# A change to a kernel

A Trainium2 kernel in raw Bass. Each change is traced through the code before it is run; then its result is given, and at the end why.

## The inputs

From the reference program:

~~~python
kernel_name = 'mk_conv_preact_d4_conv_nchw192_7a8d68'
~~~

The reference program's inputs, by name, type and shape:

~~~text
x: float32 [16, 192, 32, 32]
L0_conv_ln_w: float32 [192]
L0_conv_ln_b: float32 [192]
L0_conv_w_up: float32 [192, 768]
L0_conv_b_up: float32 [768]
L0_conv_conv_k: float32 [384, 4]
L0_conv_conv_b: float32 [384]
L0_conv_w_q: float32 [384, 384]
L0_conv_w_k: float32 [384, 384]
L0_conv_w_i: float32 [1152, 12]
L0_conv_b_i: float32 [12]
L0_conv_w_f: float32 [1152, 12]
L0_conv_b_f: float32 [12]
L0_conv_skip: float32 [384]
L0_conv_mh_w: float32 [384]
L0_conv_mh_b: float32 [384]
L0_conv_w_down: float32 [384, 192]
L0_conv_b_down: float32 [192]
L0_conv_w_lin: float32 [192, 192]
L0_conv_b_lin: float32 [192]
L0_conv_conv2_w: float32 [192, 192, 3, 3]
L0_conv_conv2_b: float32 [192]
L0_conv_bn_g: float32 [192]
L0_conv_bn_b: float32 [192]
L1_conv_preproj_w: float32 [6, 32]
L1_conv_preproj_b: float32 [6]
L1_conv_enc_w: float32 [2, 6, 3]
L1_conv_q_w: float32 [2, 6, 3]
L1_conv_k_w: float32 [2, 6, 3]
L1_conv_q_proj_w: float32 [4, 6]
L1_conv_q_proj_b: float32 [4]
L1_conv_k_proj_w: float32 [4, 6]
L1_conv_k_proj_b: float32 [4]
L1_conv_ln_gamma: float32 [4]
L1_conv_ln_beta: float32 [4]
L1_conv_raw_tau: float32 []
L1_conv_attn_gate: float32 []
L2_conv_w_off: float32 [18, 192, 3, 3]
L2_conv_b_off: float32 [18]
L2_conv_w_def: float32 [192, 1, 3, 3]
L3_conv_w_in: float32 [510, 192, 1, 1]
L3_conv_w_dw: float32 [1020, 1, 3, 3]
L3_conv_fft_w: float32 [510, 1, 1, 2, 2]
L3_conv_w_out: float32 [192, 510, 1, 1]
~~~

## The kernel

This version passes the check below. Parts that the changes do not touch are left out, as marked.

~~~python
import concourse.bass as bass
import concourse.mybir as mybir
from concourse.alu_op_type import AluOpType as AL
from contextlib import ExitStack
import numpy as np
F32 = mybir.dt.float32
BF16 = mybir.dt.bfloat16
I32 = mybir.dt.int32
ACT = mybir.ActivationFunctionType
AX = mybir.AxisListType
MAGIC = 12582912.0
PW = 37
PACE = 1.0
LATE = 0
NE = ("pe", "dve", "act", "pool", "sp")
class Tok:
    __slots__ = ("eng", "used", "sem", "val", "dma")
    def __init__(self, eng, dma=False):
        self.eng, self.used, self.dma = eng, False, dma
        self.sem = self.val = None
class Queues:
    def __init__(self, nc, ctx):
        self.nc, self.ctx = nc, ctx
        self.q = {e: [] for e in NE}
        self.sems = {}
        self.ring = {"sp": 24, "pool": 24, "act": 8}
        self.nd = {"sp": 0, "pool": 0, "act": 0}
        self.last = {}
    def __call__(self, eng, fn, *waits):
        t = Tok(eng)
        self.q[eng].append((fn, self._mark(waits), t))
        return t
    def _mark(self, waits):
        out = []
        for w in waits:
            if w is None:
                continue
            if isinstance(w, (list, tuple)):
                out += self._mark(w)
            else:
                w.used = True
                out.append(w)
        return out
    def dma(self, eng, fn, *waits):
        i = self.nd[eng] % self.ring[eng]
        self.nd[eng] += 1
        t = Tok(eng, True)
        t.used = True
        key = (eng, i)
        prev = self.last.get(key)
        t.sem, t.val = key, (prev.val if prev else 0) + 16
        self.last[key] = t
        self.q[eng].append((fn, self._mark((waits, prev)), t))
        return t
    def fence(self, eng, *waits):
        self.q[eng].append((None, self._mark(waits), Tok(eng)))
    def tail(self):
        out = list(self.last.values())
        for e in NE[:4]:
            for fn, _, t in reversed(self.q[e]):
                if fn is not None and not t.dma:
                    out.append(t)
                    break
        return out
    def number(self):
        for e in NE:
            n = k = 0
            for _, _, t in self.q[e]:
                if t.used and not t.dma:
                    if n == 12000:
                        n, k = 0, k + 1
                    n += 1
                    t.sem, t.val = (e, "c", k), n
        keys = {t.sem for e in NE for _, _, t in self.q[e] if t.sem}
        for key in sorted(keys, key=str):
            self.sems[key] = self.ctx.enter_context(self.nc.semaphore("s_" + "_".join(map(str, key))))
    def play(self, e, eng):
        seen = {}
        for fn, waits, t in self.q[e]:
            need = {}
            for w in waits:
                if w.val > max(seen.get(w.sem, 0), need.get(w.sem, 0)):
                    need[w.sem] = w.val
            for s, v in need.items():
                eng.wait_ge(self.sems[s], v)
                seen[s] = v
            if fn is None:
                continue
            ins = fn(eng)
            if t.used:
                ins.then_inc(self.sems[t.sem], 16 if t.dma else 1)
class Scalar:
    SETS = {ACT.Exp: "natural_log_exp_and_others", ACT.Ln: "natural_log_exp_and_others", ACT.Tanh: "silu_and_others",
            ACT.Sin: "silu_and_others", ACT.Silu: "silu_and_others", ACT.Gelu: "gelu_and_others"}
    def __init__(self, eng):
        self.eng, self.set = eng, None
    def activation(self, out, in_, func, **kw):
        want = self.SETS.get(func, self.set)
        if want != self.set:
            self.set = want
            self.eng.preload_act_table_set(want)
        return self.eng.activation(out, in_, func, **kw)
    def dma_start(self, out, in_):
        return self.eng.dma_start(out, in_)
    def wait_ge(self, sem, val):
        return self.eng.wait_ge(sem, val)
def shape_constants():
    c, t_ = {}, {}
    g = np.zeros((96, 96), np.float32)
    for i in range(96):
        g[i, i // 6 * 6:i // 6 * 6 + 6] = 1 / 6
    c["GA"] = g
    c["ONE"] = np.full((96, 96), 1 / 192, np.float32)
    c["ID"] = np.eye(128, dtype=np.float32)
    es = np.zeros((76, 3, 128), np.float32)
    for h in range(12):
        for part in range(3):
            es[32 * part + h, h // 4, 32 * (h % 4):32 * (h % 4) + 32] = 1
    t_["ES"] = es
    s, t = np.meshgrid(np.arange(128), np.arange(128), indexing="ij")
    t_["MK"] = np.tile(np.where(s <= t, 0, -1e30).astype(np.float32), (1, 4))
    v = np.zeros((128, 5), np.float32)
    v[:, 0], v[:, 1], v[:, 2], v[:, 3] = 1e-5, 1.0, 1e-6, 1e-18
    c["CV"] = v
    return c, {n: t_[n] for n in ("MK", "ES")}
def shape_constants2():
    c = {}
    bits = np.array([[i >> (5 - w) & 1 for w in range(6)] for i in range(64)])
    eps = np.array([[1] + [1 - 2 * (e >> (4 - w) & 1) for w in range(5)] for e in range(32)])
    m = np.zeros((64, 64), np.float32)
    cs, sn = [1, 0, -1, 0], [0, 1, 0, -1]
    for i in range(64):
        for e in range(32):
            k = int((eps[e] * bits[i]).sum()) % 4
            m[i, e], m[i, 32 + e] = cs[k] / 32, sn[k] / 32
    c["QM"] = np.concatenate([m, m], 1)
    p = np.zeros((64, 64), np.float32)
    for i in range(64):
        j = i
        for w in range(6):
            t = (w + 1) % 6
            if j >> (5 - w) & 1:
                j ^= 1 << (5 - t)
        p[j, i] = 1
    c["QP"] = p
    c["QPT"] = p.T.copy()
    c["QB"] = np.tile(bits[:, None, :].astype(np.float32), (1, 6, 1))
    zs = 1.0 - 2.0 * bits
    c["QZ"] = np.concatenate([zs, zs]).T.astype(np.float32)
    ph = np.zeros((128, 3, 2, 128), np.float32)
    for half in range(2):
        for h in range(6):
            o, r = 64 * (h % 2), 64 * half
            for e in range(32):
                ph[r + 6 * h:r + 6 * h + 6, h // 2, half, o + e] = 0.25 * eps[e]
                ph[r + 6 * h:r + 6 * h + 6, h // 2, half, o + 32 + e] = 0.25 * eps[e]
                ph[r + 36, h // 2, half, o + e] = 0.25
    c["PH"] = ph
    g = np.zeros((96, 96), np.float32)
    for i in range(96):
        g[i, i // 6 * 6:i // 6 * 6 + 6] = 1 / 6
    c["GA"] = g
    c["ID"] = np.eye(128, dtype=np.float32)
    c["I2"] = np.concatenate([np.eye(64), np.eye(64)]).astype(np.float32)
    v = np.zeros((128, 4), np.float32)
    v[:, 0], v[:, 1], v[:, 2], v[:, 3] = 1e-5, 1.0, 1e-6, 1e-18
    c["CV"] = v
    b36, b48, c36, c48, e1 = (np.zeros(n, np.float32) for n in ((128, 128), (128, 128), (36, 128), (48, 128), (128, 1)))
    for o in (0, 64):
        for i in range(36):
            b36[o + i, o + i // 6 * 6:o + i // 6 * 6 + 6] = 0.2
        for i in range(48):
            b48[o + i, o + i // 4 * 4:o + i // 4 * 4 + 4] = 0.25
        e1[o + 36] = 1
    c["B36"], c["B48"], c["E1"] = b36, b48, e1
    c["C6"] = (np.eye(6) - 1 / 6).astype(np.float32)
    c["C4"] = (np.eye(4) - 1 / 4).astype(np.float32)
    for o in (0, 64):
        c36[:, o:o + 36] = np.eye(36) - b36[0:36, 0:36] / 0.2 / 6
        c48[:, o:o + 48] = np.eye(48) - b48[0:48, 0:48]
    c["C36"], c["C48"] = c36, c48
    qp, kp = [0, 0, 1, 0, 2, 1], [0, 1, 0, 2, 0, 1]
    sel = np.zeros((128, 2, 2, 96), np.float32)
    vec = np.zeros((96, 10), np.float32)
    for gq in range(2):
        for j in range(3):
            h = 3 * gq + j
            for side in range(2):
                part = kp if side else qp
                base = 24 * side + 4 * h
                for d in range(4):
                    for e in range(6):
                        r = 32 * j + 6 * d + e
                        sel[base + d, side, gq, r] = 1
                        vec[r, 5 * side] = 1
                        vec[r, 5 * side + 3], vec[r, 5 * side + 4] = part[e] >= 1, part[e] >= 2
                for e in range(3):
                    rk, rq = 32 * j + 24 + e, 32 * j + 27 + e
                    own, other = (rk, rq) if side else (rq, rk)
                    sel[64 + base:68 + base, side, gq, own] = 1
                    vec[own, 5 * side + 1] = -1
                    vec[own, 5 * side + 3], vec[own, 5 * side + 4] = e >= 1, e >= 2
                    vec[other, 5 * side + 2] = 1
    c["SL"], c["SV"] = sel.reshape(128, 4, 96), vec
    p = np.arange(128)[:, None, None]
    blk = np.arange(8)[None, :, None]
    k = np.arange(9)[None, None, :]
    c["BY"] = (4 * blk + p // 32 + k // 3 - 1 + np.zeros((128, 8, 9))).astype(np.float32)
    c["BX"] = (p % 32 + k % 3 - 1 + np.zeros((128, 8, 9))).astype(np.float32)
    return c
def pack(parts):
    at, where = 0, {}
    for n, a in parts.items():
        w = int(np.prod(a.shape[1:]))
        where[n] = (at, a.shape)
        at += w
    out = np.zeros((128, at), np.float32)
    for n, a in parts.items():
        o = where[n][0]
        out[:a.shape[0], o:o + int(np.prod(a.shape[1:]))] = a.reshape(a.shape[0], -1)
    return out, where
def views(tile, where):
    out = {}
    for n, (o, s) in where.items():
        v = tile[0:s[0], o:o + int(np.prod(s[1:]))]
        if len(s) == 3:
            v = v.rearrange("p (a b) -> p a b", a=s[1])
        elif len(s) == 4:
            v = v.rearrange("p (a b c) -> p a b c", a=s[1], b=s[2])
        out[n] = v
    return out
class Banks:
    def __init__(self, tiles):
        self.t, self.free, self.i, self.held = tiles, [[] for _ in tiles], 0, set()
    def take(self):
        while self.i in self.held:
            self.i = (self.i + 1) % len(self.t)
        i = self.i
        self.i = (i + 1) % len(self.t)
        return i
    def hold(self, i=None):
        i = self.take() if i is None else i
        self.held.add(i)
        return i
    def drop(self, *banks):
        self.held -= set(banks)
    def pair(self):
        n = len(self.t)
        while self.i % 2 or self.i + 1 >= n or {self.i, self.i + 1} & self.held:
            self.i = (self.i + 1) % n
        i = self.i
        self.i = (i + 2) % n
        return i
def bc(ap, n):
    return ap.unsqueeze(len(ap.shape)).to_broadcast(list(ap.shape) + [n])
def group_norm(Q, B, C, S, x, out, wx, wout):
    t = []
    for k in range(2):
        for h in range(2):
            t.append(Q("dve", lambda e, k=k, h=h: e.bn_stats(S["st"][:, k, h, :], x[:, k, 512 * h:512 * h + 512]), wx, S["free"]))
    yield
    a = [Q("dve", lambda e, k=k: e.bn_aggr(S["mv"][:, k, :], S["st"][:, k, :, :]), t) for k in range(2)]
    yield
    i = B.hold()
    ps = B.t[i]
    m1 = Q("pe", lambda e: e.matmul(ps[0:96, 0:2], C["GA"], S["mv"][:, :, 0], start=True, stop=True), a, B.free[i])
    yield
    gm = Q("dve", lambda e: e.tensor_copy(S["gm"], ps[0:96, 0:2]), m1, S["free"])
    d = Q("dve", lambda e: e.tensor_tensor(S["d"], S["mv"][:, :, 0], S["gm"], AL.subtract), gm, a)
    d2 = Q("dve", lambda e: e.tensor_tensor(S["d"], S["d"], S["d"], AL.mult), d)
    v = Q("dve", lambda e: e.tensor_tensor(S["v"], S["d"], S["mv"][:, :, 1], AL.add), d2)
    yield
    m2 = Q("pe", lambda e: e.matmul(ps[0:96, 8:10], C["GA"], S["v"], start=True, stop=True), v, gm)
    yield
    l = Q("act", lambda e: e.activation(S["r"], ps[0:96, 8:10], ACT.Ln, bias=C["CV"][0:96, 0:1]), m2, S["free"])
    B.free[i] = [l]
    B.drop(i)
    r = Q("act", lambda e: e.activation(S["r"], S["r"], ACT.Exp, scale=-0.5), l)
    yield
    o = [Q("dve", lambda e, k=k: e.tensor_scalar(out[:, k, :], x[:, k, :], S["gm"][:, k:k + 1], S["r"][:, k:k + 1], AL.subtract, AL.mult), r, wout)
         for k in range(2)]
    S["free"] = o
    return o
class Arena:
    def __init__(self, tile, at=0):
        self.tile, self.at, self.top = tile, at, 0
# ... lines 287 to 299 left out
def gn_scratch(ar):
    sm = ar([96, 16])
    return {"st": ar([96, 2, 2, 6]), "mv": sm[:, 0:4].rearrange("p (a b) -> p a b", a=2), "gm": sm[:, 4:6], "d": sm[:, 6:8],
            "v": sm[:, 8:10], "r": sm[:, 10:12], "free": []}
class Lag:
    def __init__(self, n):
        self.n, self.q = n, []
    def push(self, fn):
        self.q.append(fn)
        if len(self.q) > self.n:
            self.q.pop(0)()
    def flush(self):
        while self.q:
            self.q.pop(0)()
def weave(*live):
    pos = [0.0] * len(live)
    alive = list(range(len(live)))
    while alive:
        j = min(alive, key=lambda q: pos[q])
        try:
            pos[j] += (next(live[j][0]) or 1.0) / live[j][1]
        except StopIteration:
            alive.remove(j)
def abreast(*gens):
    alive = list(gens)
    while alive:
        for g in list(alive):
            try:
                next(g)
            except StopIteration:
                alive.remove(g)
        yield
def paced(g, n):
    for _ in g:
        yield n
def run(g):
    for _ in g:
        pass
def H(h):
    return slice(512 * h, 512 * h + 512)
class Layer0:
    def __init__(self, Q, ar, banks, stats, dram, wl, cl):
        self.Q, self.B, self.stats, self.dram = Q, Banks(banks), stats, dram
        wt, ct = ar([128, dram["WA"].shape[1]]), ar([128, dram["CA"].shape[1]])
        W, C = self.W, self.C = views(wt, wl), views(ct, cl)
        B = self.B
# ... lines 346 to 350 left out
        self.S = gn_scratch(ar)
# ... lines 352 to 379 left out
        self.f = {}
        tw = Q.dma("sp", lambda e: e.dma_start(wt, dram["WA"]))
        tc = Q.dma("act", lambda e: e.dma_start(ct, dram["CA"]))
        qq, kk = self.qq, self.kk
        mk, es = self.zs[0][:, 0, 0:512], self.zs[0][0:76, 1, 0:384]
        tm = [Q.dma("act", lambda e: e.dma_start(mk, dram["CT"][:, 0:512])), Q.dma("act", lambda e: e.dma_start(es, dram["CT"][0:76, 512:896]))]
        gw = self.zs[0][:, 2, 0:216]
        GW = {nm: gw[:, 108 * n:108 * n + 108].rearrange("p (a b) -> p a b", a=9) for n, nm in enumerate(("WI", "WF"))}
        tm.append(Q.dma("act", lambda e: e.dma_start(gw, dram["WT"][:, 0:216])))
        tq = Q.dma("act", lambda e: e.dma_start(qq[:, 0:3, 0:384], dram["WT"][:, 216:1368].rearrange("p (a b) -> p a b", a=3)))
        tk = Q.dma("act", lambda e: e.dma_start(kk[:, 0:3, 0:384], dram["WT"][:, 1368:2520].rearrange("p (a b) -> p a b", a=3)))
        z0 = [Q("pool", lambda e, v=v, c=c: e.memset(v, c)) for v, c in
              ((wg, 0.0), (self.xin[:, :, 0:3], 0.0), (self.yp, 0.0), (self.v1[0], 1.0), (self.v1[1], 1.0), (self.mp, 0.0),
# ... lines 393 to 420 left out
    def ahead(self, b):
        Q, f, p = self.Q, self.f, b % 2
        xn = self.xn[p]
        lx = Q.dma("sp", lambda e: e.dma_start(xn, self.dram["x"][b].rearrange("(k p) n -> p k n", k=2)), f.get(f"xn{p}"))
        yield
        yield
        f[f"gn{p}"] = yield from group_norm(Q, self.B, self.C, self.S, xn, xn, [lx, self.ready], None)
# ... lines 428 to 729 left out
    def conv(self, b):
# ... lines 731 to 752 left out
        f["yp"] = [yot[-1]]
        st = Q.dma("sp", lambda e: e.dma_start(self.dram["y"][b].rearrange("(k p) n -> p k n", k=2), yo), yot)
        f["yo"] = [st, self.ss]
        self.stored.append(st)
    def scan(self, b, NB):
        yield from self.project(b)
        g = self.ahead(b + 1) if b + 1 < NB else iter(())
        for n, _ in enumerate(self.chunks(b)):
            yield
            if n > 7:
                next(g, None)
        run(g)
# ... lines 765 to 779 left out
def host_a(i):
    n = lambda k: np.asarray(i["L0_conv_" + k])
    row = lambda a, p: np.ascontiguousarray(a.reshape(-1, p, *a.shape[1:]).swapaxes(0, 1))
    w = {"WU": row(n("w_up"), 96), "LNW": row(n("ln_w"), 96), "LNB": row(n("ln_b"), 96), "BU": row(n("b_up"), 128),
         "CK": row(n("conv_k"), 128), "CB": row(n("conv_b"), 128), "WQ": row(n("w_q"), 128), "WK": row(n("w_k"), 128),
         "BI": n("b_i")[:, None], "BF": n("b_f")[:, None],
         "SK": row(n("skip"), 128), "MW": row(n("mh_w"), 128), "MB": row(n("mh_b"), 128), "WD": row(n("w_down"), 128),
         "BD": row(n("b_down"), 96), "WL": row(n("w_lin"), 96), "BL": row(n("b_lin"), 96),
         "C2": row(n("conv2_w").transpose(1, 2, 3, 0).reshape(192, 9 * 192), 96), "C2B": row(n("conv2_b"), 96),
         "BG": row(n("bn_g"), 96), "BB": row(n("bn_b"), 96)}
    t = {"WI": row(n("w_i"), 128), "WF": row(n("w_f"), 128), "QT": row(n("w_q").T, 128), "KT": row(n("w_k").T, 128)}
    return w, t
def host_b(i):
# ... lines 793 to 795 left out
    def twice(v):
        out = np.zeros((128, 1), v.dtype)
        out[0:len(v), 0] = out[64:64 + len(v), 0] = v
        return out
    q = np.stack([a["enc_w"], a["q_w"], a["k_w"]])
    w = {"AN": rep(q.transpose(3, 0, 1, 2).reshape(3, 36), 64), "PRE": np.tile(a["preproj_w"], (1, 3)),
         "PB": np.tile(a["preproj_b"], 6)[:, None],
         "JQ": a["q_proj_w"], "JK": a["k_proj_w"],
         "JB": np.concatenate([np.tile(a["q_proj_b"], 6), np.tile(a["k_proj_b"], 6)])[:, None],
         "LG": twice(np.tile(a["ln_gamma"], 12)), "LB": twice(np.tile(a["ln_beta"], 12)),
# ... lines 806 to 814 left out
    def pairs(v):
        v = np.concatenate([v, np.zeros((2, *v.shape[1:]), v.dtype)])
        return np.ascontiguousarray(v.reshape(4, 64, 2, -1).transpose(2, 1, 0, 3).reshape(128, 4, -1))
# ... lines 818 to 830 left out
def prepare(Q, ar, tmp, B, dram, wl, cl, tl):
    wt, ct = ar([128, dram["WB"].shape[1]]), ar([128, dram["CB"].shape[1]])
    W, C = views(wt, wl), views(ct, cl)
    TW = views(tmp([128, dram["WS"].shape[1]]), tl)
    tw = Q.dma("sp", lambda e: e.dma_start(wt, dram["WB"]))
    tc = Q.dma("sp", lambda e: e.dma_start(ct, dram["CB"]))
    base = tmp.at
    tt_ = TW["WIN"]
    ts = Q.dma("sp", lambda e: e.dma_start(tmp.tile[:, base - dram["WS"].shape[1]:base], dram["WS"]))
    P = {"W": W, "C": C}
    out = [tw, tc]
    def mm(lhsT, rhs, m, n, *w):
        i = B.take()
        ps = B.t[i]
        t = Q("pe", lambda e: e.matmul(ps[0:m, 0:n], lhsT, rhs, start=True, stop=True), tw, tc, B.free[i], *w)
        return i, ps[0:m, 0:n], t
    def dve(fn, *w):
        return Q("dve", fn, *w)
# ... lines 849 to 862 left out
    def tt(o, a, b, op, *w):
        return dve(lambda e: e.tensor_tensor(o, a, b, op), *w)
# ... lines 865 to 900 left out
    KR, KI = kr[0], ki[0]
# ... lines 902 to 974 left out
def norm_exp(Q, C, ap, ps, col, scale, w, wo, rows):
    t = Q("act", lambda e: e.activation(ap, ps, ACT.Ln, bias=C["CV"][0:rows, col:col + 1], scale=scale), w, wo)
    return t, Q("act", lambda e: e.activation(ap, ap, ACT.Exp, scale=-0.5), t)
class Layer1:
    def __init__(self, Q, ar, P, banks):
        self.Q, self.P, self.B = Q, P, Banks(banks)
        self.S = gn_scratch(ar)
# ... lines 982 to 1013 left out
    def run(self, x, wx, hooks):
# ... lines 1015 to 1083 left out
        for p in range(3):
# ... lines 1085 to 1087 left out
            for hh in range(2):
                for sd in range(2):
# ... lines 1090 to 1101 left out
                    def back(p=p, hh=hh, sd=sd, sqt=sqt, ns=ns):
                        for h in range(2):
                            t = Q("pe", lambda e, h=h: e.matmul(z[64 * h:64 * h + 64, :], P["ZT"][:, 2 * (2 * p + hh) + sd, :], self.sq[ns[h]],
                                  start=p == 0 and hh == 0 and sd == 0, stop=p == 2 and hh == 1 and sd == 1), sqt, B.free[zb])
                            f[f"p{ns[h]}"] = t
                        zt.append(t)
# ... lines 1108 to 1198 left out
                        def back(t=t, n=n, tb=tb, m=m, hd=hd, o=o, ob=ob, last=last):
                            w = Q("pe", lambda e: e.matmul(o[64 * m:64 * m + 64, :], self.va[:, tb, 64 * hd:64 * hd + 64], self.p[n], start=tb == 0, stop=tb == 7), t, vt, B.free[ob])
                            f[f"p{n}"] = w
                            if n >= 4:
                                f[f"r{n - 4}"] = w
                            last.append(w)
# ... lines 1205 to 1219 left out
        def finish(g):
            nf, key = nfs[g]
            t = Q("act", lambda e: e.activation(nf, nf, ACT.Exp, scale=-1.0), lt[g])
            t = Q("dve", lambda e: e.tensor_tensor(fq[:, g, :], fq[:, g, :], nf, AL.mult), t, lt[g])
            f[key] = t
            t = Q("dve", lambda e: e.scalar_tensor_tensor(fq[:, g, :], fq[:, g, :], W["AG"], x[:, g, :], AL.mult, AL.add), t, gn)
            hooks[g](t)
            out.append(t)
# ... lines 1228 to 1247 left out
    def wide(self, i):
        return self.wides[i // 2][:, :]
class Layer2:
    NG = 6
    def __init__(self, Q, ar, sh, P, banks, imgs, izero):
        self.Q, self.P, self.B, self.imgs = Q, P, Banks(banks), imgs
        self.S = gn_scratch(ar)
# ... lines 1255 to 1271 left out
    def run(self, x, wx, shared):
# ... lines 1273 to 1277 left out
        H = (slice(0, 512), slice(512, 1024))
# ... lines 1279 to 1296 left out
        for r in range(4):
            for cy in range(2):
                for cx in range(2):
                    dst = i4[r + 2 - cy:r + 31 - cy:4, 2 - cx:34 - cx, 2 * cy + cx, :].rearrange("b w c -> w b c")
                    dm.append(Q.dma("sp", lambda e, dst=dst, r=r: e.dma_start(dst, self.xt[32 * r:32 * r + 32, :, :]), xtt, f[f"img{self.b % 2}"]))
        f["xt"] = dm
        i = B.take()
# ... lines 1304 to 1347 left out
        def weigh(c, gts):
            tk = self.tk[c % 2]
            t = Q("dve", lambda e: e.tensor_tensor(tk, tk, W["WDF"], AL.mult), gts)
            for n in (4, 2, 1):
                t = Q("pool", lambda e, n=n: e.tensor_tensor(tk[:, 0:n, :], tk[:, 0:n, :], tk[:, n:2 * n, :], AL.add), t)
            return Q("pool", lambda e: e.tensor_tensor(tk[:, 0, :], tk[:, 0, :], tk[:, 8, :], AL.add), t)
# ... lines 1354 to 1367 left out
        def gather(n):
            m = self.n % self.NG
            self.n += 1
            gb = self.g[m]
            gds.append((m, Q.dma("pool", lambda e: e.indirect_dma_start(gb, None, img, bass.IndirectOffsetOnAxis(ap=ii[:, n:n + 1], axis=0)), it, dm, f.get(f"g{m}"))))
        def corner(n):
            m, gd = gds[n]
            cts.append(Q("act", lambda e, gb=self.g[m], tk=self.tk[n // 9 % 2]: e.activation(tk[:, n % 9, :], gb[:, 0:192], ACT.Copy, scale=self.w4[:, 0, n:n + 1]), gd, wt, f.get(f"tk{n // 9 % 2}")))
# ... lines 1376 to 1383 left out
        for c in range(8):
            tk = self.tk[c % 2]
            gts = []
            for k in range(9):
# ... lines 1388 to 1395 left out
                if n + self.NG < 72:
                    gather(n + self.NG)
                if k == 1 and pgts:
                    wt_ = weigh(c - 1, pgts)
                if k == 7 and c:
                    bk = back(c - 1, wt_)
                if k > 6:
# ... lines 1403 to 1415 left out
class Layer3:
    def __init__(self, Q, ar, sh, P, banks, dram, pad, zeroed):
        self.Q, self.P, self.B, self.dram = Q, P, Banks(banks), dram
        self.S = gn_scratch(ar)
# ... lines 1420 to 1431 left out
    def run(self, x, wx, b):
        Q, P, B, C, W, f = self.Q, self.P, self.B, self.P["C"], self.P["W"], self.f
        xg, ss, xf = self.xg, self.ss, self.xf
        H = (slice(0, 512), slice(512, 1024))
# ... lines 1436 to 1473 left out
        def product(J, held, ga):
            for h, (i, t) in enumerate(held):
                m = Q("dve", lambda e, ps=B.t[i], J=J, h=h: e.tensor_tensor(self.gg[:, J, H[h]], ps[:, :], self.ac[:, H[h]], AL.mult), t, ga, f.get("gg"))
                B.free[i] = [m]
                B.drop(i)
                ggt.append(m)
            f["ac"] = [m, ggt[-2]]
# ... lines 1481 to 1508 left out
            def filters(dgm=dgm):
                for h in range(2):
                    i = B.hold()
                    ps = B.t[i]
                    for tap in range(6):
                        r0 = 16 * h + 2 * (tap // 3)
                        t = Q("pe", lambda e, ps=ps, tap=tap, r0=r0: e.matmul(ps[:, :], dgm[:, tap, :], h4[:, r0:r0 + 16, tap % 3:tap % 3 + 32],
                              start=tap == 0, stop=tap == 5), hws[1], dg, B.free[i])
                        if tap % 2:
                            yield
                    held.append((i, t))
            def taps(J=J):
                for tap in range(9):
                    dy, dx = tap // 3, tap % 3
                    if tap:
                        t = Q("dve", lambda e, a=a, J=J, dy=dy, dx=dx, tap=tap: e.scalar_tensor_tensor(a, h3[:, dy:dy + 32, dx:dx + 32], W["DA"][:, J, tap:tap + 1], a, AL.mult, AL.add), t)
                    else:
                        t = Q("dve", lambda e, a=a, J=J: e.tensor_scalar(a, h3[:, 0:32, 0:32], W["DA"][:, J, 0:1], None, AL.mult), hws[0], f.get("ac"))
                    yield
                f["hp0"] = t
# ... lines 1529 to 1552 left out
        self.fin = out
        self.out = [Q.dma("sp", lambda e, b=b: e.dma_start(self.dram["out"][b].rearrange("(k p) n -> p k n", k=2), x), out)]
def build(nc, dram, NB, lay, debug=()):
    with ExitStack() as ctx:
        arena = ctx.enter_context(nc.sbuf_tensor("arena", [128, 52100], F32))
        wide = [ctx.enter_context(nc.psum_tensor(f"ps{i}", [128, 1024], F32)) for i in range(4)]
        banks = [wide[i // 2][:, 512 * (i % 2):512 * (i % 2) + 512] for i in range(8)]
        Q = Queues(nc, ctx)
# ... lines 1561 to 1584 left out
        for im in range(2):
            for r in range(0, PW * PW, 128):
                n = min(128, PW * PW - r)
                iz.append(Q.dma("sp", lambda e, im=im, r=r, n=n: e.dma_start(dram["img"][im][r:r + n, :], zr[0:n, :]), z))
        tail = Q.tail()
        for e in NE:
# ... lines 1591 to 1606 left out
        def fetch(b, w):
            if b < NB:
                ld[b] = [Q.dma("sp", lambda e: e.dma_start(yb, img(dram["y"], b)), w),
                         Q.dma("sp", lambda e: e.dma_start(half, img(dram["x"], b)[:, 1, :]), w)]
        def fetch0(b, w):
            if b < NB:
                ld[b].append(Q.dma("sp", lambda e: e.dma_start(x0[:, 0, :], img(dram["x"], b)[:, 0, :]), w))
        def affine(b):
            if b < NB:
                pre[b] = []
                for k in range(2):
                    t = Q("dve", lambda e, k=k: e.tensor_scalar(yb[:, k, :], yb[:, k, :], bn[:, k, 2:3], bn[:, k, 3:4], AL.mult, AL.add), ld[b][0], bnt)
                    pre[b].append(Q("dve", lambda e, k=k: e.scalar_tensor_tensor(yb[:, k, :], yb[:, k, :], 0.01, yb[:, k, :], AL.mult, AL.max), t))
        def add0(b):
            if b < NB:
                wx[b] = [Q("dve", lambda e: e.tensor_tensor(x0[:, 0, :], x0[:, 0, :], yb[:, 0, :], AL.add), pre[b], ld[b][2])]
        def add1(b, w):
            if b < NB:
                wx[b].append(Q("dve", lambda e: e.tensor_tensor(x0[:, 1, :], half, yb[:, 1, :], AL.add), pre[b], ld[b][1], w))
                L1.f["xg"] = L1.f["ts1"] = wx[b]
        def keep(b, g, w):
            passed[b].append(Q.dma("sp", lambda e: e.dma_start(img(dram["y"], b)[:, g, :], L1.fq[:, g, :]), w))
            L1.f["fq"] = passed[b]
        def first(b):
            def half0(w):
                affine(b + 1)
                keep(b, 0, w)
                fetch0(b + 1, w)
            def half1(w):
                keep(b, 1, w)
                add1(b + 1, w)
            yield from L1.run(x0, wx[b], (half0, half1, lambda w: fetch(b + 1, w), lambda: add0(b + 1)))
        def second():
            free = []
            for b in range(NB):
                w = Q.dma("sp", lambda e, b=b: e.dma_start(xb[1], img(dram["y"], b)), passed[b], free)
                for _ in range(4):
                    yield
                yield from L2.run(xb[1], w, L3.fin)
                yield from L3.run(xb[1], L2.out, b)
                free = L3.out
        def some(g, n):
            for _, v in zip(range(n), g):
                yield v
# ... lines 1651 to 1656 left out
        for step in range(NB + 1):
# ... lines 1658 to 1664 left out
            for d in debug:
                if step == d[0]:
                    Q.dma("sp", lambda e, d=d: e.dma_start(dram[d[1]], d[2](locals() | {"xb": xb, "L1": L1, "L2": L2, "L3": L3, "P": P})), Q.tail())
        Q.number()
        with nc.Block() as block:
            @block.tensor
            def _(eng):
                Q.play("pe", eng)
            @block.vector
            def _(eng):
                Q.play("dve", eng)
            @block.scalar
            def _(eng):
                Q.play("act", Scalar(eng))
            @block.gpsimd
            def _(eng):
                Q.play("pool", eng)
            @block.sync
            def _(eng):
                Q.play("sp", eng)
                for t in Q.last.values():
                    eng.wait_ge(Q.sems[t.sem], t.val)
NX = 2
def layout(i, NB):
    wa, wt = host_a(i)
    wb, ws = host_b(i)
    arr, lay = {}, {}
    ca, ct = shape_constants()
    for n, p in (("WA", wa), ("WT", wt), ("CA", ca), ("CT", ct), ("WB", wb), ("CB", shape_constants2()), ("WS", ws)):
        arr[n], lay[n] = pack(p)
    arr["x"] = np.ascontiguousarray(np.asarray(i["x"])[:NB].reshape(NB, 192, 1024))
    return arr, lay
def kernel(**inputs):
# ... lines 1698 to 1700 left out
    NB = 16
    nc = _bacc.Bacc("TRN2", target_bir_lowering=False, num_devices=1)
    arrays, lay = layout(inputs, NB)
    dram = {n: nc.dram_tensor(n, a.shape, mybir.dt.from_np(a.dtype), kind="ExternalInput").ap() for n, a in arrays.items()}
    dram["out"] = nc.dram_tensor("out", (NB, 192, 1024), F32, kind="ExternalOutput").ap()
    dram["y"] = nc.dram_tensor("y", [NB, 192, 1024], F32).ap()
    dram["img"] = [nc.dram_tensor(f"img{i}", [PW * PW, 768], F32).ap() for i in range(2)]
# ... lines 1708 to 1711 left out
~~~

## The check

Each version is built for the chip and then run in the instruction-level simulator with its race detector on. The run must end, and the outputs must be finite and agree with the reference within bounds. A version can fail by a data race, a semaphore race, a deadlock, NaN or inf, wrong values, a read of memory that it has not written, or a refusal by the build. The simulator fills memory that was never written with NaN and refuses most reads of bytes that still belong to an earlier tile.

## Change 1, to the kernel above

~~~diff
--- before.py
+++ after.py
@@ -79,6 +79,7 @@
         for fn, waits, t in self.q[e]:
             need = {}
             for w in waits:
+                if e=="pe" and w.eng==e and not w.dma: continue
                 if w.val > max(seen.get(w.sem, 0), need.get(w.sem, 0)):
                     need[w.sem] = w.val
             for s, v in need.items():
~~~

### Trace

1. The diff has one hunk, inside `Queues.play`. In the loop over `waits`, a token `w` is skipped when `e=="pe"`, `w.eng=="pe"` and `not w.dma`. Touched: the `need` and `seen` entries for keys `("pe","c",k)` while the PE stream is emitted. No tile, PSUM bank, shape, pool or index changes, and no operand is new.

2. Do increments or numbering shift? `_mark` sets `w.used = True` when the instruction is queued, long before `play`. `number()` gives `t.sem, t.val = (e, "c", k), n` to every used non-DMA token. Both still count tokens whose only waiter was PE. Say the first PE token used is `m1`: value 1 of `("pe","c",0)`; the next used one gets 2; at 12000 the counter rolls to `("pe","c",1)`, value 1. `if t.used: ins.then_inc(...)` still emits each +1, so a wait such as the `m1` wait by `gm` on DVE meets the same value. A token that only PE waited for now increments with no waiter, which leaves every threshold right.

3. Can a skip drop a wait on another engine or a DMA? `Q.dma` builds `Tok(eng, True)`, so `w.dma` is true and its waits stay; the printed DMA calls use "sp", "act" and "pool" anyway. In `group_norm`, `m1` waits `a` (eng "dve") and `B.free[i]`, which is set to `[l]` (eng "act"); `m2` waits `v, gm`, both "dve". None has `w.eng == "pe"`. The removed set is exactly PE compute tokens in PE's own list.

4. Does `seen` go wrong? `seen` is local to one `play` call. On PE, a `("pe","c",k)` key now never enters `need`, so `seen` never records it, and no other key shares its name: DVE uses `("dve","c",k)`, a DMA uses `("sp",i)` and the like. Waits on those keys are deduplicated as before.

5. What hazard could a PE-on-PE wait have covered? Read after write: PE writes only PSUM and cannot read it, as the Trainium skill's TensorE page states (no SBUF write port, no PSUM read port). So one matmul's result reaches another only through a DVE or ACT copy, whose token is not PE's. Write after read in SBUF needs PE to write SBUF, which is impossible. What is left is write after write in PSUM.

6. Is write after write ordered by the queue alone? The Trainium skill's PSUM page says MATMULs start and complete in program order, so PSUM writes land in issue order; only LDWEIGHTS is pulled ahead, and that merely reads SBUF. An early LDWEIGHTS could read bytes another engine is still writing only if that engine's wait were missing, and step 3 keeps it. Sample: `filters` issues taps 0, 1, ..., 5 into `ps` with `start=tap == 0`, `stop=tap == 5`; every tap waits `hws[1], dg, B.free[i]`, with no earlier tap among them. `product` then waits the last `t`. The order of taps 0 to 5 never rested on a PE semaphore.

7. The warning there: different row tiles writing one bank × quadrant may collide. Do printed PE waits guard that? In Layer1's first `back`, h=0 writes `z[0:64]` and h=1 writes `z[64:128]`, different quadrants; waits are `sqt, B.free[zb]`. The attention `back` writes `o[64*m:64*m+64]` for tb 0..7 from `self.va[:, tb, ...]`, all partitions, a full row span; it waits `t, vt, B.free[ob]`. No printed pair relies on a PE token between row tiles. Lines in `run`, `maxima`, `norm`, `attend` and `prepare` that may pass one are left out.

8. Bank reuse: the writer of a new group waits `B.free[i]`, the evacuating reader, printed as ACT (`[l]`) or DVE (`[m]`). Those waits remain, so a read by DVE or ACT stays ahead of the next matmul on that bank.

9. Fences and the end: `tail()` includes PE's last token, and a PE fence that carried it would now lose just that item, while the other engines' and DMA tokens stay. Other engines still wait on PE's token. An own-engine wait on an already issued instruction gates nothing else, so its removal cannot create a cycle; fewer waits cannot deadlock. The final SP loop waits on DMA tokens only.

10. Weighing: the removed waits could cover only PSUM write after write on PE, which issue order with in-order completion settles. The riskiest access is a matmul writing a bank × quadrant just written by another row tile, in left-out lines. The forecast is that the version passes.

Verdict before the run: it passes the check (chance of passing: 92 in 100).

### Result

The version passed the check.

## Why change 1 passed

A near version failed with a data race:

~~~text
RaceCondition: Single-core race (core 0)
READ(arena) without proper synchronization with prior op WRITE(arena) which is Activation instruction #7, but this READ is only synchronized with Activation instructions through #0.
Prior Instruction I-46452 : ACT Activation out=[dt.float32@arena_set+9547:[[52100, 96], [1, 2]]] in=[dt.float32@ps2_set+8:[[1024, 96], [1, 2]], dt.float32@arena_set+8630:[[52100, 96], [1, 1]], 1, 0] func=ActivationFunctionType.Ln  update:S[s_act_c_0]++1
Current Instruction I-46453 : ACT Activation out=[dt.float32@arena_set+9547:[[52100, 96], [1, 2]]] in=[dt.float32@arena_set+9547:[[52100, 96], [1, 2]], 0, -0.5, 0] func=ActivationFunctionType.Exp  update:S[s_act_c_0]++1
~~~

From that version to this one:

~~~diff
--- before.py
+++ after.py
@@ -80,5 +80,5 @@
             need = {}
             for w in waits:
-                if e=="act" and w.eng==e and not w.dma: continue
+                if e=="pe" and w.eng==e and not w.dma: continue
                 if w.val > max(seen.get(w.sem, 0), need.get(w.sem, 0)):
                     need[w.sem] = w.val
~~~

The kernel stays correct because the skip is limited to the Tensor engine's own compute tokens: `if e=="pe" and w.eng==e and not w.dma: continue`. That engine writes only PSUM, through matmul, and cannot read it. So no matmul reads an earlier one's result directly, and none overwrites SBUF operands. What remains is two writes to one PSUM bank, and the PSUM skill page states that matmuls start and complete in program order. The likeliest break was bank reuse after evacuation; `B.free[i]` holds tokens such as `[l]` (ACT) or `[m]` (DVE), which are not skipped. In `filters`, no tap waits for an earlier tap.

The near version skipped the same kind of token for "act". In `group_norm`, `l` writes `S["r"]` by Ln, and `r` reads and rewrites it by Exp with `l` as its only wait. The message names that pair, I-46452 and I-46453, both at `arena_set+9547`: the read needed Activation #7 and was synchronized only through #0. In this version `e` is "act" there, so the wait stays. The message shows that in-order issue on ACT does not order a read after a write.

The trace in hindsight. The forecast was right. Steps 5 and 6 decided it: PE cannot read its own results, and its writes land in issue order. Step 3 correctly kept every DMA and foreign token. Step 7 left a doubt about matmuls from different row tiles in left-out lines; the simulator run reports no such conflict, but that settles nothing for the chip, where the skill page asks software to order such writes. Steps 7 and 8 rest on printed bank users only. The trace did not set PE against ACT, where an in-place pair such as `l` and `r` needs its own-engine wait.

To carry over. When own-engine waits are dropped for one engine, check whether that engine can read what it writes, whether its completions are in program order and, for matmuls, whether different row tiles write one bank × quadrant: for this kernel's matmuls into PSUM the wait was spare, while ACT's in-place Ln then Exp on `S["r"]` needed it.
